# A change to a kernel

A Trainium2 kernel in raw Bass. Each change is traced through the code before it is run; then its result is given, and at the end why.

## The kernel

This version passes the check below. Lines that stand in the diff are not repeated here, as marked.

~~~python
from contextlib import ExitStack
import concourse.bass as bass
from concourse import mybir
F32 = mybir.dt.float32
F16 = mybir.dt.float16
BF16 = mybir.dt.bfloat16
I32 = mybir.dt.int32
U32 = mybir.dt.uint32
ALU = mybir.AluOpType
ACT = mybir.ActivationFunctionType
# ... lines 11 to 33 stand in the diff
    tiles = batch // P
# ... lines 35 to 60 stand in the diff
        def ps(name, shape):
            return ctx.enter_context(nc.psum_tensor(name, shape, F32))
        def sem(name):
# ... lines 64 to 85 stand in the diff
        w1 = sb("w1", [P, len(k1), n_h1])
        w2 = sb("w2", [P, m1, n_h2])
        w3 = sb("w3", [P, m2])
# ... lines 89 to 151 stand in the diff
        @block.gpsimd
# ... lines 153 to 254 stand in the diff
                    else:
# ... lines 256 to 437 stand in the diff
    from concourse import mybir
# ... lines 439 to 453 stand in the diff
~~~

## The check

Each version is built for the chip and then run in the instruction-level simulator with its race detector on. The run must end, and the outputs must be finite and agree with the reference within bounds. A version can fail by a data race, a semaphore race, a deadlock, NaN or inf, wrong values, a read of memory that it has not written, or a refusal by the build. The simulator fills memory that was never written with NaN and refuses most reads of bytes that still belong to an earlier tile.

## Change 1, to the kernel above

~~~diff
--- before.py
+++ after.py
@@ -11,23 +11,29 @@
 P = 128
 DMA = 16
 FEATURES = 27
-GROUP = 4
-LOOKED_UP = [range(0, 9, 3), range(14, 20, 3)]
-GATHERED = [range(1, 13, 3), range(2, 14, 3), range(9, 21, 3), range(13, 25, 3), range(23, 27), range(20, 22)]
-FIRST = ["u0", "u1", "u2", "g0", "u3", "g1", "u4", "g2", "g3", "u5", "u6", "g4"]
-LAST_LOOK_UP = 3
-KEEP_WARM = 10
-ONEHOT_ACT = (2, 3)
+D = 128
+LOOKED = [0, 3, 6, 9, 14, 17, 20, 21, 23]
+GATHERED = [[1, 2, 4, 5], [7, 8, 10, 11], [12, 13, 15, 16], [18, 19, 22], [24, 25, 26]]
+FEATURE_AT = [*LOOKED, *(f for group in GATHERED for f in group)]
+CHUNKS = 8
+VOCAB = P * CHUNKS
+N_LOOK = len(LOOKED)
+N_GATHER = FEATURES - N_LOOK
+GROUPS = len(GATHERED)
+RING = 2
 SIDE = FEATURES - 1
-PER_BANK = 16
-CHUNKS = 8
+QUARTERS = 4
+STEPS = 8
+ORDER = [
+    "T9", "D0.0", "D0.1", "D0.2", "D0.3", "T10", "Z0",
+    "D1.0", "V0", "D1.1", "H0", "D1.2", "I0", "D1.3", "Y0", "T11", "Z1", "T12", "V1", "T13", "H1", "T14", "I1",
+    "D2.0", "Y1", "D2.1", "D2.2", "D2.3", "T15", "Z2", "T16", "V2", "H2", "T17", "I2", "T18", "Y2", "T19",
+    "D3.0", "D3.1", "D3.2", "D3.3", "Z3", "V3", "H3", "I3", "Y3",
+]
 def pair_of(i):
     return i * (i - 1) // 2
-def span(group):
-    return slice(group[0], group[-1] + 1, group.step)
-def build(nc, dense_ctx, ids, tables, W_top1, b_top1, W_top2, b_top2, W_top3, y):
+def build(nc, dense_ctx, ids_rows, ids_look, tbl_look, tables, W_top1, b_top1, W_top2, b_top2, W_top3, y):
     batch, n_dense = dense_ctx.shape
-    d = tables[0].shape[1]
     n_in, n_h1 = W_top1.shape
     n_h2 = W_top2.shape[1]
     pairs = pair_of(FEATURES)
@@ -35,26 +41,11 @@
     k1 = [(k, min(P, n_in - k)) for k in range(0, n_in, P)]
     m1, m2 = n_h1 // P, n_h2 // P
     half1 = m1 // 2
-    zt_cut = len(k1) - 1
-    k_last = k1[-1][1]
-    rounds = P // PER_BANK
-    half_rounds = rounds // 2
-    assert m2 == 2 and d == P and n_in == pairs + n_dense
-    looked_groups = [*LOOKED_UP, GATHERED[-1]]
-    looked = [f for group in looked_groups for f in group]
-    gathered = [f for group in GATHERED for f in group]
-    n_look = len(looked) - len(GATHERED[-1])
-    assert sorted(looked[:n_look] + gathered) == list(range(FEATURES))
-    rows = tables[looked[0]].shape[0]
-    assert all(tables[f].shape[0] == rows for f in looked) and rows % CHUNKS == 0 and rows <= 2048
-    V = rows // CHUNKS
-    V16 = V // 16 * 16
-    dve_banks = (len(GATHERED) + 1) // 2
-    act_banks = len(GATHERED) // 2
-    n_tables = len(looked)
-    last_group = len(GATHERED) - 1
-    group_of = [g for g, group in enumerate(looked_groups) for _ in group]
-    place_of = [n for group in looked_groups for n in range(len(group))]
+    assert n_in == pairs + n_dense and m2 == 2 and m1 == 4 and tiles == 4
+    def turned_by_dve(n):
+        return n > N_LOOK and n % 2 == 0
+    def turned_before(n, dve):
+        return sum(turned_by_dve(x) == dve for x in range(n))
     with ExitStack() as ctx:
         def sb(name, shape, dt=F32):
             return ctx.enter_context(nc.sbuf_tensor(name, shape, dt))
@@ -64,22 +55,20 @@
             return ctx.enter_context(nc.semaphore(name))
         ident = sb("ident", [P, P])
         ident16 = sb("ident16", [P, P], F16)
-        vocab_col = sb("vocab_col", [V, CHUNKS], I32)
-        vocab = sb("vocab", [V, CHUNKS, P], F16)
+        vocab_col = sb("vocab_col", [P, CHUNKS], I32)
+        vocab = sb("vocab", [P, CHUNKS, P], F16)
         ids_all = sb("ids_all", [P, tiles, FEATURES], I32)
-        ids16 = sb("ids16", [P, n_tables, tiles], F16)
-        vocab_bias = sb("vocab_bias", [V, CHUNKS])
-        one = sb("one", [V, 1])
-        distance = sb("distance", [V, CHUNKS, P], F16)
-        ids_row = sb("ids_row", [V, n_tables, batch], F16)
-        onehot = sb("onehot", [V, n_tables, CHUNKS, P], BF16)
-        tbl = sb("tbl", [V, n_tables, CHUNKS, d])
-        rest = sb("rest", [V, n_tables, CHUNKS, d])
-        third = sb("third", [V, n_tables, CHUNKS, d], BF16)
-        X = sb("X", [P, 2, len(gathered), d])
-        ET = sb("ET", [P, P, FEATURES])
-        G = sb("G", [SIDE, SIDE, P])
-        Z = sb("Z", [P, n_in])
+        ids_l = sb("ids_l", [N_LOOK, batch], I32)
+        ids16 = sb("ids16", [N_LOOK, batch], F16)
+        ids_row = sb("ids_row", [P, N_LOOK, batch], F16)
+        tbl = sb("tbl", [P, N_LOOK, CHUNKS, D])
+        rest = sb("rest", [P, RING, CHUNKS, D])
+        third = sb("third", [P, RING, CHUNKS, D], BF16)
+        onehot = sb("onehot", [P, RING, CHUNKS, batch], BF16)
+        X = sb("X", [P, 2, N_GATHER, D])
+        ET = sb("ET", [P, (batch + 32) * FEATURES])
+        G = sb("G", [SIDE, 2, SIDE, P])
+        Z = sb("Z", [P, 2, n_in])
         ZT = sb("ZT", [P, len(k1), P])
         h1T = sb("h1T", [P, m1, P])
         h2T = sb("h2T", [P, m2, P])
@@ -89,63 +78,47 @@
         b1 = sb("b1", [P, m1])
         b2 = sb("b2", [P, m2])
         y_sb = sb("y_sb", [P, tiles])
-        ps_x = [ps(f"ps_x{i}", [P, GROUP, P]) for i in range(2)]
-        ps_l = [ps(f"ps_l{i}", [P, GROUP, P]) for i in range(2)]
-        ps_g = [ps(f"ps_g{i}", [P, GROUP, P]) for i in range(2)]
-        ps_m = [ps(f"ps_m{i}", [P, GROUP, P]) for i in range(2)]
-        ps_z = ps_m[0][:, :, :].rearrange("p a b -> p (a b)")
-        ps_zt = ps_m
-        ps_h1 = ps_g
-        ps_h2 = ps_m
-        ps_y = ps_g[0]
-        ps_look = [*ps_l, ps_x[last_group % 2]]
-        ps_ids = [*ps_x, *ps_l, *ps_g, ps_m[0]]
+        ps_l = [ps(f"ps_l{i}", [P, batch]) for i in range(2)]
+        ps_x = [ps(f"ps_x{i}", [P, 4, P]) for i in range(2)]
+        ps_g = [ps(f"ps_g{i}", [P, 512]) for i in range(2)]
+        ps_m = [ps(f"ps_m{i}", [P, 4, P]) for i in range(2)]
+        ps_ids = [*ps_g, *ps_l]
+        by_sample = ET[:, 0:batch * FEATURES].rearrange("d (b f) -> d b f", f=FEATURES)
         def high(x):
             return x.bitcast(BF16)[:, 1::2]
         ident_zero, ident_ready, ident16_ready = sem("ident_zero"), sem("ident_ready"), sem("ident16_ready")
         numbered, vocab_ready = sem("numbered"), sem("vocab_ready")
-        ids_in, ids16_ready = sem("ids_in"), sem("ids16_ready")
-        bias_ready = sem("bias_ready")
-        ids_spread = sem("ids_spread")
-        row_ready = sem("row_ready")
-        tbl_in = [sem(f"tbl_in{k}") for k in range(n_tables)]
-        rest_ready, third_ready = sem("rest_ready"), sem("third_ready")
-        onehot_ready = [sem(f"onehot_ready{k}") for k in range(n_tables)]
-        distance_ready = sem("distance_ready")
-        looked_up = [sem(f"looked_up{k}") for k in range(n_look)]
-        x_in = [[sem(f"x_in{b}{g}") for g in range(len(GATHERED))] for b in range(2)]
-        dense_in, w1_in, w2_in, small_in = sem("dense_in"), sem("w1_in"), sem("w2_in"), sem("small_in")
-        turned = [sem(f"turned{g}") for g in range(len(GATHERED))]
-        et_x = [sem("et_x_dve"), sem("et_x_act")]
-        et_l = [sem("et_l_dve"), sem("et_l_act")]
-        dots = sem("dots")
-        g_dve, g_act = sem("g_dve"), sem("g_act")
-        z_laid = sem("z_laid")
-        z_kept = sem("z_kept")
-        z_turned = sem("z_turned")
-        zt_dve, zt_act = sem("zt_dve"), sem("zt_act")
-        h1_done = sem("h1_done")
-        h1_dve, h1_act = sem("h1_dve"), sem("h1_act")
-        h2_done = sem("h2_done")
-        h2_dve, h2_act = sem("h2_dve"), sem("h2_act")
+        ids_in, look_in, ids16_ready = sem("ids_in"), sem("look_in"), sem("ids16_ready")
+        ids_spread, row_ready = sem("ids_spread"), sem("row_ready")
+        tbl_in = [sem(f"tbl_in{f}") for f in range(N_LOOK)]
+        rest_ready, third_ready, onehot_ready = sem("rest_ready"), sem("third_ready"), sem("onehot_ready")
+        looked_up, et_l = sem("looked_up"), sem("et_l")
+        edge_ready = sem("edge_ready")
+        x_in = [[sem(f"x_in{b}{g}") for g in range(GROUPS)] for b in range(2)]
+        turned = sem("turned")
+        et_x_dve, et_x_act = sem("et_x_dve"), sem("et_x_act")
+        dense_in, w1_in, w2_in, small_in = [sem("dense_in0"), sem("dense_in1")], sem("w1_in"), sem("w2_in"), sem("small_in")
+        dots, g_dve, g_act = sem("dots"), sem("g_dve"), sem("g_act")
+        z_laid, z_kept, z_turned, zt_kept = sem("z_laid"), sem("z_kept"), sem("z_turned"), sem("zt_kept")
+        h1_done, h1_dve, h1_act = sem("h1_done"), sem("h1_dve"), sem("h1_act")
+        h2_done, h2_dve, h2_act = sem("h2_done"), sem("h2_dve"), sem("h2_act")
         y_done, y_kept, y_out = sem("y_done"), sem("y_kept"), sem("y_out")
         dense_tiles = dense_ctx.rearrange("(p t) c -> t p c", t=tiles)
         block = ctx.enter_context(nc.Block())
         @block.sync
         def _(sp):
-            sp.dma_start(ids_all[:, :, :], ids.rearrange("(p t) f -> p t f", t=tiles)).then_inc(ids_in, DMA)
-            for k, f in enumerate(looked):
-                table = tables[f].rearrange("(v c) d -> v (c d)", c=CHUNKS)
-                to = tbl[:, k, :, :].rearrange("v c d -> v (c d)")
-                sp.dma_start(to[0:V16, :], table[0:V16, :]).then_inc(tbl_in[k], DMA)
-                sp.dma_start(to[V16:V, :], table[V16:V, :]).then_inc(tbl_in[k], DMA)
-            sp.dma_start(Z[:, pairs:n_in], dense_tiles[0, :, :]).then_inc(dense_in, DMA)
+            sp.dma_start(ids_all[:, :, :], ids_rows.rearrange("(p t) f -> p t f", t=tiles)).then_inc(ids_in, DMA)
+            sp.dma_start(ids_l[:, :], ids_look).then_inc(look_in, DMA)
+            for f in range(N_LOOK):
+                sp.dma_start(tbl[:, f, :, :].rearrange("v c d -> v (c d)"), tbl_look[f, :, :]).then_inc(tbl_in[f], DMA)
+            for t in range(2):
+                sp.dma_start(Z[:, t, pairs:n_in], dense_tiles[t, :, :]).then_inc(dense_in[t], DMA)
             for c, (k, kn) in enumerate(k1):
                 sp.dma_start(w1[0:kn, c, :], W_top1[k:k + kn, :]).then_inc(w1_in, DMA)
             sp.dma_start(w2[:, :, :], W_top2.rearrange("(c p) n -> p c n", p=P)).then_inc(w2_in, DMA)
-            with sp.Fori(1, tiles) as t:
-                sp.wait_ge(z_turned, t)
-                sp.dma_start(Z[:, pairs:n_in], dense_tiles[t, :, :]).then_inc(dense_in, DMA)
+            for t in range(2, tiles):
+                sp.wait_ge(z_turned, t - 1)
+                sp.dma_start(Z[:, t % 2, pairs:n_in], dense_tiles[t, :, :]).then_inc(dense_in[t % 2], DMA)
             sp.wait_ge(y_kept, tiles)
             sp.dma_start(y.rearrange("(p t) o -> p (t o)", t=tiles), y_sb[:, :]).then_inc(y_out, DMA)
             sp.wait_ge(y_out, DMA)
@@ -153,102 +126,105 @@
         def _(pool):
             pool.memset(ident[:, :], 0.0).then_inc(ident_zero, 1)
             pool.iota(vocab_col[:, :], pattern=[[1, CHUNKS]], base=0, channel_multiplier=CHUNKS).then_inc(numbered, 1)
-            pool.memset(one[:, :], 1.0).then_inc(numbered, 1)
             pool.wait_ge(ident_zero, 1)
             pool.affine_select(out=ident[:, :], in_=ident[:, :], compare_op=ALU.not_equal, fill=1.0,
                                base=0, pattern=[[-1, P]], channel_multiplier=1).then_inc(ident_ready, 1)
+            pool.memset(ET[:, batch * FEATURES:(batch + 1) * FEATURES], 0.0).then_inc(edge_ready, 1)
             pool.wait_ge(ids_in, DMA)
             for t in range(tiles):
-                q = 0
-                for g, group in enumerate(GATHERED if t else GATHERED[:-1]):
+                at = 0
+                for g, group in enumerate(GATHERED):
                     if t >= 2:
-                        pool.wait_ge(turned[g], t - 1)
+                        pool.wait_ge(turned, (t - 2) * GROUPS + g + 1)
                     for f in group:
                         pool.indirect_dma_start(
-                            out=X[:, t % 2, q, :], out_offset=None, in_=tables[f][:, :],
+                            out=X[:, t % 2, at, :], out_offset=None, in_=tables[f][:, :],
                             in_offset=bass.IndirectOffsetOnAxis(ap=ids_all[:, t, f:f + 1].bitcast(U32), axis=0),
                         ).then_inc(x_in[t % 2][g], DMA)
-                        q += 1
+                        at += 1
         @block.tensor
         def _(pe):
-            def look_up(k, half, t):
-                g, n = group_of[k], place_of[k]
-                if half == 0:
-                    if n == 0 and t:
-                        pe.wait_ge(et_l[g], t)
-                    if k == n_look:
-                        pe.wait_ge(et_x[last_group % 2], last_group // 2)
+            def spread_ids(f):
+                if f >= len(ps_ids):
+                    pe.wait_ge(row_ready, f - len(ps_ids) + 1)
+                pe.matmul(ps_ids[f % len(ps_ids)][:, 0:batch], ident16[0:N_LOOK, f:f + 1].to_broadcast([N_LOOK, P]),
+                          ids16[:, :], start=True, stop=True).then_inc(ids_spread, 1)
+            def look_up(f):
+                if f >= 2:
+                    pe.wait_ge(et_l, f - 1)
+                pe.wait_ge(third_ready, f + 1)
+                pe.wait_ge(onehot_ready, f + 1)
+                slot = f % RING
+                for c in range(CHUNKS):
+                    parts = (high(tbl[:, f, c, :]), high(rest[:, slot, c, :]), third[:, slot, c, :])
+                    for n, part in enumerate(parts):
+                        last = pe.matmul(ps_l[f % 2][:, :], part, onehot[:, slot, c, :],
+                                         start=(c == 0 and n == 0), stop=(c == CHUNKS - 1 and n == 2))
+                last.then_inc(looked_up, 1)
+            def turn(n):
+                t, g = divmod(n, GROUPS)
+                size = len(GATHERED[g])
+                at = sum(len(x) for x in GATHERED[:g])
+                pe.wait_ge(x_in[t % 2][g], (t // 2 + 1) * DMA * size)
+                if n >= 2:
+                    if turned_by_dve(n - 2):
+                        pe.wait_ge(et_x_dve, turned_before(n - 1, True))
+                    else:
+                        pe.wait_ge(et_x_act, turned_before(n - 1, False))
+                for x in range(size):
+                    last = pe.transpose(ps_x[n % 2][:, x, :], X[:, t % 2, at + x, :], ident[:, :])
+                last.then_inc(turned, 1)
+            def products(t, r):
+                e = t * QUARTERS + r
+                if r == 0:
                     if t == 0:
-                        pe.wait_ge(third_ready, k + 1)
-                    pe.wait_ge(onehot_ready[k], t + 1)
-                for c in range(half * CHUNKS // 2, (half + 1) * CHUNKS // 2):
-                    for part, values in enumerate((high(tbl[:, k, c, :]), high(rest[:, k, c, :]), third[:, k, c, :])):
-                        last = pe.matmul(ps_look[g][:, n, :], values, onehot[:, k, c, :],
-                                         start=(c == 0 and part == 0), stop=(c == CHUNKS - 1 and part == 2))
-                if half and k < n_look:
-                    last.then_inc(looked_up[k], 1)
-                elif half and k == n_tables - 1:
-                    last.then_inc(turned[last_group], 1)
-            def turn(g, t):
-                group = GATHERED[g]
-                q = sum(len(x) for x in GATHERED[:g])
-                loads = t // 2 + 1 if t % 2 or g < last_group else t // 2
-                pe.wait_ge(x_in[t % 2][g], loads * DMA * len(group))
-                before = t * (dve_banks, act_banks)[g % 2] + g // 2
-                if before:
-                    pe.wait_ge(et_x[g % 2], before)
-                for n in range(len(group)):
-                    last = pe.transpose(ps_x[g % 2][:, n, :], X[:, t % 2, q + n, :], ident[:, :])
-                last.then_inc(turned[g], 1)
-            def products(t):
-                todo = [(k, half) for k in range(n_look) for half in range(2)] if t + 1 < tiles else []
-                def look_up_next():
-                    if todo:
-                        look_up(*todo.pop(0), t + 1)
-                def fill_wait():
-                    look_up_next()
-                    if t + 1 == tiles:
-                        for _ in range(KEEP_WARM):
-                            pe.matmul(ps_l[0][:, 0, :], ident16[:, :], ident16[:, :], start=True, stop=True)
-                look_up_next()
-                pe.wait_ge(et_x[0], (t + 1) * dve_banks)
-                pe.wait_ge(et_x[1], (t + 1) * act_banks)
-                pe.wait_ge(et_l[0], t + 1)
-                pe.wait_ge(et_l[1], t + 1)
+                        pe.wait_ge(et_l, N_LOOK)
+                        pe.wait_ge(edge_ready, 1)
+                    pe.wait_ge(et_x_dve, turned_before((t + 1) * GROUPS, True))
+                    pe.wait_ge(et_x_act, turned_before((t + 1) * GROUPS, False))
+                if e >= 2:
+                    pe.wait_ge(g_dve, 2 * (e - 1))
+                    pe.wait_ge(g_act, 2 * (e - 1))
+                for n in range(STEPS):
+                    for h in range(2):
+                        first = (t * P + 64 * h + r * STEPS + n) * FEATURES
+                        two = ET[:, first:first + 64 * FEATURES].rearrange("d (s w) -> d s w", s=2)
+                        last = pe.matmul(ps_g[e % 2][64 * h:64 * h + 64, n * 2 * SIDE:(n + 1) * 2 * SIDE],
+                                         two[:, :, 0:32], two[:, :, 1:FEATURES], start=True, stop=True)
+                last.then_inc(dots, 1)
+            def lay(t):
+                pe.wait_ge(g_dve, 2 * QUARTERS * (t + 1))
+                pe.wait_ge(g_act, 2 * QUARTERS * (t + 1))
                 if t:
+                    pe.wait_ge(h2_act, t)
+                out = ps_m[0][:, :, :].rearrange("p a b -> p (a b)")
+                for i in range(1, FEATURES):
+                    last = pe.transpose(out[:, pair_of(i):pair_of(i + 1)], G[0:i, t % 2, i - 1, :], ident[0:i, 0:i])
+                last.then_inc(z_laid, 1)
+            def turn_z(t):
+                pe.wait_ge(z_kept, t + 1)
+                pe.wait_ge(dense_in[t % 2], (t // 2 + 1) * DMA)
+                if t:
+                    pe.wait_ge(h2_dve, t)
+                for c, (k, kn) in enumerate(k1):
+                    last = pe.transpose(ps_m[1][0:kn, c, :], Z[:, t % 2, k:k + kn], ident[:, :])
+                last.then_inc(z_turned, 1)
+            def first_layer(t):
+                pe.wait_ge(zt_kept, t + 1)
+                if t == 0:
+                    pe.wait_ge(w1_in, len(k1) * DMA)
+                else:
                     pe.wait_ge(y_kept, t)
-                for r in range(rounds):
-                    if r >= 2:
-                        pe.wait_ge((g_dve, g_act)[r % 2], t * half_rounds + r // 2)
-                    bank = ps_g[r % 2][:, :, :].rearrange("p a b -> p (a b)")
-                    for n in range(PER_BANK):
-                        p = r * PER_BANK + n
-                        last = pe.matmul(bank[0:SIDE, n * SIDE:(n + 1) * SIDE], ET[:, p, 0:SIDE],
-                                         ET[:, p, 1:FEATURES], start=True, stop=True)
-                    last.then_inc(dots, 1)
-                fill_wait()
-                pe.wait_ge(g_dve, (t + 1) * half_rounds)
-                pe.wait_ge(g_act, (t + 1) * half_rounds)
-                for i in range(1, FEATURES):
-                    last = pe.transpose(ps_z[:, pair_of(i):pair_of(i + 1)], G[0:i, i - 1, :], ident[0:i, 0:i])
-                last.then_inc(z_laid, 1)
-                fill_wait()
-                pe.wait_ge(z_kept, t + 1)
-                pe.wait_ge(dense_in, (t + 1) * DMA)
-                for c, (k, kn) in enumerate(k1):
-                    bank, slot = (ps_zt[0], c) if c < zt_cut else (ps_zt[1], 0)
-                    last = pe.transpose(bank[0:kn, slot, :], Z[:, k:k + kn], ident[:, :])
-                last.then_inc(z_turned, 1)
-                fill_wait()
-                pe.wait_ge(zt_dve, t + 1)
-                pe.wait_ge(zt_act, t + 1)
                 for m in range(m1):
                     for c, (k, kn) in enumerate(k1):
-                        last = pe.matmul(ps_h1[1 - m // half1][:, m % half1, :], w1[0:kn, c, m * P:(m + 1) * P],
-                                         ZT[0:kn, c, :], start=(c == 0), stop=(c == len(k1) - 1))
+                        last = pe.matmul(ps_l[m // half1][:, (m % half1) * P:(m % half1 + 1) * P],
+                                         w1[0:kn, c, m * P:(m + 1) * P], ZT[0:kn, c, :],
+                                         start=(c == 0), stop=(c == len(k1) - 1))
                     if m % half1 == half1 - 1:
                         last.then_inc(h1_done, 1)
-                look_up_next()
+            def second_layer(t):
+                if t == 0:
+                    pe.wait_ge(w2_in, DMA)
                 for half in range(2):
                     if half == 0:
                         pe.wait_ge(h1_act, (t + 1) * half1)
@@ -256,182 +232,175 @@
                         pe.wait_ge(h1_dve, (t + 1) * half1)
                     for m in range(m2):
                         for c in range(half * half1, (half + 1) * half1):
-                            last = pe.matmul(ps_h2[1 - m][:, 0, :], w2[:, c, m * P:(m + 1) * P], h1T[:, c, :],
+                            last = pe.matmul(ps_m[m][:, 0, :], w2[:, c, m * P:(m + 1) * P], h1T[:, c, :],
                                              start=(c == 0), stop=(c == m1 - 1))
                         if half:
                             last.then_inc(h2_done, 1)
-                look_up_next()
+            def third_layer(t):
+                if t == 0:
+                    pe.wait_ge(small_in, 3 * DMA)
                 pe.wait_ge(h2_act, t + 1)
                 pe.wait_ge(h2_dve, t + 1)
                 for c in range(m2):
-                    last = pe.matmul(ps_y[:, 0, 0:1], h2T[:, c, :], w3[:, c:c + 1],
-                                     start=(c == 0), stop=(c == m2 - 1))
+                    last = pe.matmul(ps_l[0][:, 0:1], h2T[:, c, :], w3[:, c:c + 1], start=(c == 0), stop=(c == m2 - 1))
                 last.then_inc(y_done, 1)
-                look_up_next()
-                return todo
             pe.wait_ge(ident16_ready, 1)
-            pe.wait_ge(ids16_ready, len(looked_groups))
-            for k in range(n_tables):
-                for t in range(tiles):
-                    last = pe.matmul(ps_ids[k][0:V, t, :], ids16[:, k, t:t + 1].to_broadcast([P, V]), ident16[:, :],
-                                     start=True, stop=True)
-                last.then_inc(ids_spread, 1)
-            pe.wait_ge(row_ready, n_tables)
+            pe.wait_ge(ids16_ready, 1)
+            for f in range(N_LOOK):
+                spread_ids(f)
+            pe.wait_ge(row_ready, N_LOOK)
             pe.wait_ge(ident_ready, 1)
-            for step in FIRST:
-                if step[0] == "u":
-                    look_up(int(step[1:]), 0, 0)
-                    look_up(int(step[1:]), 1, 0)
+            for f in range(N_LOOK):
+                look_up(f)
+                turn(f)
+            for step in ORDER:
+                stage, t, r = step[0], int(step[1:].split(".")[0]), int(step.split(".")[-1]) if "." in step else 0
+                if stage == "T":
+                    turn(t)
+                elif stage == "D":
+                    products(t, r)
+                elif stage == "Z":
+                    lay(t)
+                elif stage == "V":
+                    turn_z(t)
+                elif stage == "H":
+                    first_layer(t)
+                elif stage == "I":
+                    second_layer(t)
                 else:
-                    turn(int(step[1:]), 0)
-            pe.wait_ge(w1_in, len(k1) * DMA)
-            pe.wait_ge(w2_in, DMA)
-            pe.wait_ge(small_in, 3 * DMA)
-            left = products(0)
-            for t in range(1, tiles):
-                for g in range(len(GATHERED)):
-                    turn(g, t)
-                    share = -(-len(left) // (LAST_LOOK_UP - g + 1)) if 1 <= g <= LAST_LOOK_UP else 0
-                    for _ in range(share):
-                        look_up(*left.pop(0), t)
-                left = products(t)
-        def et_part(group, bank):
-            return ET[:, :, span(group)].rearrange("d p f -> d f p"), bank[:, 0:len(group), :]
-        def g_round(r):
-            to = G[:, :, r * PER_BANK:(r + 1) * PER_BANK].rearrange("j i p -> j p i")
-            bank = ps_g[r % 2][:, :, :].rearrange("p a b -> p (a b)")
-            return to, bank[0:SIDE, 0:PER_BANK * SIDE].rearrange("j (p i) -> j p i", i=SIDE)
+                    third_layer(t)
+        def et_part(n):
+            t, g = divmod(n, GROUPS)
+            size = len(GATHERED[g])
+            at = N_LOOK + sum(len(x) for x in GATHERED[:g])
+            to = by_sample[:, t * P:(t + 1) * P, at:at + size].rearrange("d p f -> d f p")
+            return to, ps_x[n % 2][:, 0:size, :]
+        def g_part(t, r, q):
+            to = G[:, t % 2, :, 32 * q + r * STEPS:32 * q + (r + 1) * STEPS].rearrange("j i p -> j p i")
+            bank = ps_g[(t * QUARTERS + r) % 2][32 * q:32 * q + SIDE, 0:STEPS * 2 * SIDE]
+            bank = bank.rearrange("j (p s i) -> j p s i", s=2, i=SIDE)
+            return to, bank[:, :, q % 2, :]
         @block.vector
         def _(dve):
-            def make_onehot(k, t):
-                shape = [V, CHUNKS, P]
-                mine = ids_row[:, k, bass.ds(t * P, P)].unsqueeze(1).to_broadcast(shape)
-                dve.tensor_tensor(onehot[:, k, :, :], mine, vocab[:, :, :], ALU.is_equal).then_inc(onehot_ready[k], 1)
-            def cut(k):
-                def flat(x):
-                    return x[:, k, :, :].rearrange("v c d -> v (c d)")
-                dve.wait_ge(tbl_in[k], 2 * DMA)
-                dve.tensor_tensor(flat(rest), flat(tbl), high(flat(tbl)), ALU.subtract).then_inc(rest_ready, 1)
-                dve.wait_ge(rest_ready, k + 1)
-                dve.tensor_tensor(flat(third), flat(rest), high(flat(rest)), ALU.subtract).then_inc(third_ready, 1)
-            def keep_looked_up(t):
-                dve.wait_ge(looked_up[len(LOOKED_UP[0]) - 1], t + 1)
-                dve.tensor_copy(*et_part(LOOKED_UP[0], ps_l[0])).then_inc(et_l[0], 1)
-            def keep_gathered(g, t):
-                dve.wait_ge(turned[g], t + 1)
-                dve.tensor_copy(*et_part(GATHERED[g], ps_x[0])).then_inc(et_x[0], 1)
-            def make_next_first(t):
-                dve.wait_ge(looked_up[0], t + 1)
-                make_onehot(0, t + 1)
-            def products(t, more):
-                for r in range(0, rounds, 2):
-                    dve.wait_ge(dots, t * rounds + (r + 1))
-                    dve.tensor_copy(*g_round(r)).then_inc(g_dve, 1)
-                    if more:
-                        for k in range(1 + (n_look - 1) * (r // 2) // half_rounds,
-                                       1 + (n_look - 1) * (r // 2 + 1) // half_rounds):
-                            dve.wait_ge(looked_up[k], t + 1)
-                            make_onehot(k, t + 1)
+            def cut(f):
+                def flat(x, at):
+                    return x[:, at, :, :].rearrange("v c d -> v (c d)")
+                slot = f % RING
+                dve.wait_ge(tbl_in[f], DMA)
+                if f >= RING:
+                    dve.wait_ge(looked_up, f - RING + 1)
+                dve.tensor_tensor(flat(rest, slot), flat(tbl, f), high(flat(tbl, f)), ALU.subtract).then_inc(rest_ready, 1)
+                dve.wait_ge(rest_ready, f + 1)
+                dve.tensor_tensor(flat(third, slot), flat(rest, slot), high(flat(rest, slot)), ALU.subtract) \
+                   .then_inc(third_ready, 1)
+            def make_onehot(f):
+                dve.wait_ge(row_ready, f + 1)
+                shape = [P, CHUNKS, tiles, P]
+                mine = ids_row[:, f, :].rearrange("v (t p) -> v t p", p=P).unsqueeze(1).to_broadcast(shape)
+                to = onehot[:, f % RING, :, :].rearrange("v c (t p) -> v c t p", p=P)
+                dve.tensor_tensor(to, mine, vocab[:, :, :].unsqueeze(2).to_broadcast(shape), ALU.is_equal) \
+                   .then_inc(onehot_ready, 1)
+            def keep_turned(n):
+                dve.wait_ge(turned, n + 1)
+                dve.tensor_copy(*et_part(n)).then_inc(et_x_dve, 1)
+            def keep_products(t, r):
+                dve.wait_ge(dots, t * QUARTERS + r + 1)
+                if r == 0 and t >= 2:
+                    dve.wait_ge(z_laid, t - 1)
+                for q in range(2):
+                    dve.tensor_copy(*g_part(t, r, q)).then_inc(g_dve, 1)
+            def keep_z(t):
                 dve.wait_ge(z_laid, t + 1)
-                dve.tensor_copy(Z[:, 0:pairs], ps_z[:, 0:pairs]).then_inc(z_kept, 1)
-                dve.wait_ge(z_turned, t + 1)
-                dve.tensor_copy(ZT[:, 0:zt_cut, :], ps_zt[0][:, 0:zt_cut, :]).then_inc(zt_dve, 1)
+                if t >= 2:
+                    dve.wait_ge(z_turned, t - 1)
+                dve.tensor_copy(Z[:, t % 2, 0:pairs], ps_m[0][:, :, :].rearrange("p a b -> p (a b)")[:, 0:pairs]) \
+                   .then_inc(z_kept, 1)
+            def keep_h1(t):
                 dve.wait_ge(h1_done, t * 2 + 2)
                 for m in range(half1, m1):
-                    dve.tensor_scalar(h1T[:, m, :], ps_h1[0][:, m - half1, :], b1[:, m:m + 1], 0.0, ALU.add, ALU.max) \
-                       .then_inc(h1_dve, 1)
+                    dve.tensor_scalar(h1T[:, m, :], ps_l[1][:, (m - half1) * P:(m - half1 + 1) * P], b1[:, m:m + 1], 0.0,
+                                      ALU.add, ALU.max).then_inc(h1_dve, 1)
+            def keep_h2(t):
                 dve.wait_ge(h2_done, t * m2 + 2)
-                dve.tensor_scalar(h2T[:, 1, :], ps_h2[0][:, 0, :], b2[:, 1:2], 0.0, ALU.add, ALU.max) \
-                   .then_inc(h2_dve, 1)
-                if more:
-                    keep_looked_up(t + 1)
+                dve.tensor_scalar(h2T[:, 1, :], ps_m[1][:, 0, :], b2[:, 1:2], 0.0, ALU.add, ALU.max).then_inc(h2_dve, 1)
+            def keep_y(t):
                 dve.wait_ge(y_done, t + 1)
-                dve.tensor_copy(y_sb[:, bass.ds(t, 1)], ps_y[:, 0, 0:1]).then_inc(y_kept, 1)
-            dve.wait_ge(ids_in, DMA)
-            k = 0
-            for group in looked_groups:
-                dve.tensor_copy(ids16[:, k:k + len(group), :],
-                                ids_all[:, :, span(group)].rearrange("p t f -> p f t")).then_inc(ids16_ready, 1)
-                k += len(group)
+                dve.tensor_copy(y_sb[:, t:t + 1], ps_l[0][:, 0:1]).then_inc(y_kept, 1)
             dve.wait_ge(ident_ready, 1)
             dve.tensor_copy(ident16[:, :], ident[:, :]).then_inc(ident16_ready, 1)
+            dve.wait_ge(look_in, DMA)
+            dve.tensor_copy(ids16[:, :], ids_l[:, :]).then_inc(ids16_ready, 1)
             dve.wait_ge(vocab_ready, 1)
-            for k in range(n_tables):
-                cut(k)
-                if k not in ONEHOT_ACT:
-                    dve.wait_ge(row_ready, k + 1)
-                    make_onehot(k, 0)
-            make_next_first(0)
+            for f in range(N_LOOK):
+                cut(f)
+                make_onehot(f)
             dve.wait_ge(small_in, 3 * DMA)
-            products(0, True)
-            with dve.Fori(1, tiles - 1) as t:
-                keep_gathered(0, t)
-                make_next_first(t)
-                for g in range(2, len(GATHERED), 2):
-                    keep_gathered(g, t)
-                products(t, True)
-            for g in range(0, len(GATHERED), 2):
-                keep_gathered(g, tiles - 1)
-            products(tiles - 1, False)
+            for step in ORDER:
+                stage, t, r = step[0], int(step[1:].split(".")[0]), int(step.split(".")[-1]) if "." in step else 0
+                if stage == "T":
+                    if turned_by_dve(t):
+                        keep_turned(t)
+                elif stage == "D":
+                    keep_products(t, r)
+                elif stage == "Z":
+                    keep_z(t)
+                elif stage == "H":
+                    keep_h1(t)
+                elif stage == "I":
+                    keep_h2(t)
+                elif stage == "Y":
+                    keep_y(t)
         @block.scalar
         def _(act):
-            def keep_looked_up(g, t):
-                act.wait_ge(looked_up[len(LOOKED_UP[0]) - 1 if g == 0 else n_look - 1], t + 1)
-                act.copy(*et_part(LOOKED_UP[g], ps_l[g])).then_inc(et_l[g], 1)
-            def keep_gathered(g, t):
-                act.wait_ge(turned[g], t + 1)
-                act.copy(*et_part(GATHERED[g], ps_x[g % 2])).then_inc(et_x[g % 2], 1)
-            def products(t):
-                for r in range(1, rounds, 2):
-                    act.wait_ge(dots, t * rounds + (r + 1))
-                    act.copy(*g_round(r)).then_inc(g_act, 1)
+            def keep_looked_up(f):
+                act.wait_ge(looked_up, f + 1)
+                act.copy(by_sample[:, :, f], ps_l[f % 2][:, :]).then_inc(et_l, 1)
+            def keep_turned(n):
+                act.wait_ge(turned, n + 1)
+                act.copy(*et_part(n)).then_inc(et_x_act, 1)
+            def keep_products(t, r):
+                act.wait_ge(dots, t * QUARTERS + r + 1)
+                if r == 0 and t >= 2:
+                    act.wait_ge(z_laid, t - 1)
+                for q in range(2, 4):
+                    act.copy(*g_part(t, r, q)).then_inc(g_act, 1)
+            def keep_zt(t):
                 act.wait_ge(z_turned, t + 1)
-                act.copy(ZT[0:k_last, zt_cut, :], ps_zt[1][0:k_last, 0, :]).then_inc(zt_act, 1)
+                act.copy(ZT[:, :, :], ps_m[1][:, 0:len(k1), :]).then_inc(zt_kept, 1)
+            def keep_h1(t):
                 act.wait_ge(h1_done, t * 2 + 1)
                 for m in range(half1):
-                    act.activation(h1T[:, m, :], ps_h1[1][:, m, :], ACT.Relu, bias=b1[:, m:m + 1]).then_inc(h1_act, 1)
+                    act.activation(h1T[:, m, :], ps_l[0][:, m * P:(m + 1) * P], ACT.Relu, bias=b1[:, m:m + 1]) \
+                       .then_inc(h1_act, 1)
+            def keep_h2(t):
                 act.wait_ge(h2_done, t * m2 + 1)
-                act.activation(h2T[:, 0, :], ps_h2[1][:, 0, :], ACT.Relu, bias=b2[:, 0:1]).then_inc(h2_act, 1)
-            act.wait_ge(numbered, 1)
-            act.copy(vocab_bias[:, :], vocab_col[:, :]).then_inc(bias_ready, 1)
-            act.copy(vocab[:, :, :], vocab_col[:, :].unsqueeze(2).to_broadcast([V, CHUNKS, P])).then_inc(vocab_ready, 1)
-            for k in range(n_tables):
-                act.wait_ge(ids_spread, k + 1)
-                act.copy(ids_row[:, k, :].rearrange("v (t p) -> v t p", p=P), ps_ids[k][0:V, :, :]) \
-                   .then_inc(row_ready, 1)
+                act.activation(h2T[:, 0, :], ps_m[0][:, 0, :], ACT.Relu, bias=b2[:, 0:1]).then_inc(h2_act, 1)
             with nc.allow_non_contiguous_dma(reason="biases and W_top3, one value per partition"):
                 act.dma_start(b1[:, :], b_top1.rearrange("(m p) -> p m", p=P)).then_inc(small_in, DMA)
                 act.dma_start(b2[:, :], b_top2.rearrange("(m p) -> p m", p=P)).then_inc(small_in, DMA)
                 act.dma_start(w3[:, :], W_top3.rearrange("(m p) o -> p (m o)", p=P)).then_inc(small_in, DMA)
-            act.wait_ge(bias_ready, 1)
-            act.wait_ge(numbered, 2)
-            for n, k in enumerate(ONEHOT_ACT):
-                if n == 0:
-                    act.wait_ge(row_ready, k + 1)
-                else:
-                    act.wait_ge(onehot_ready[ONEHOT_ACT[n - 1]], 1)
-                for c in range(CHUNKS):
-                    act.activation(distance[:, c, :], ids_row[:, k, 0:P], ACT.Abs, bias=vocab_bias[:, c:c + 1],
-                                   scale=-1.0).then_inc(distance_ready, 1)
-                act.wait_ge(distance_ready, (n + 1) * CHUNKS)
-                act.activation(onehot[:, k, :, :], distance[:, :, :], ACT.Relu, bias=one[:, :], scale=-1.0) \
-                   .then_inc(onehot_ready[k], 1)
-            for step in FIRST:
-                n = int(step[1:])
-                if step[0] == "g":
-                    keep_gathered(n, 0)
-                elif n == n_tables - 1:
-                    keep_gathered(last_group, 0)
-                elif n < n_look and place_of[n] == len(LOOKED_UP[group_of[n]]) - 1:
-                    keep_looked_up(group_of[n], 0)
+            act.wait_ge(numbered, 1)
+            act.copy(vocab[:, :, :], vocab_col[:, :].unsqueeze(2).to_broadcast([P, CHUNKS, P])).then_inc(vocab_ready, 1)
+            for f in range(N_LOOK):
+                act.wait_ge(ids_spread, f + 1)
+                act.copy(ids_row[:, f, :], ps_ids[f % len(ps_ids)][:, 0:batch]).then_inc(row_ready, 1)
+            for f in range(N_LOOK):
+                keep_looked_up(f)
+                keep_turned(f)
             act.wait_ge(small_in, 3 * DMA)
-            products(0)
-            with act.Fori(1, tiles) as t:
-                for g in range(1, len(GATHERED), 2):
-                    keep_gathered(g, t)
-                    if g == LAST_LOOK_UP:
-                        keep_looked_up(1, t)
-                products(t)
+            for step in ORDER:
+                stage, t, r = step[0], int(step[1:].split(".")[0]), int(step.split(".")[-1]) if "." in step else 0
+                if stage == "T":
+                    if not turned_by_dve(t):
+                        keep_turned(t)
+                elif stage == "D":
+                    keep_products(t, r)
+                elif stage == "V":
+                    keep_zt(t)
+                elif stage == "H":
+                    keep_h1(t)
+                elif stage == "I":
+                    keep_h2(t)
 def kernel(**inputs):
     import numpy as np
     import concourse.bacc as bacc
@@ -439,15 +408,33 @@
     from concourse.bass_utils import run_bass_kernel_spmd
     nc = bacc.Bacc("TRN2", target_bir_lowering=False, num_devices=1)
     arrays, aps = {}, {}
-    for name, value in inputs.items():
+    def give(name, value):
         value = np.ascontiguousarray(value)
         arrays[f"in_{name}"] = value
         aps[name] = nc.dram_tensor(f"in_{name}", value.shape, mybir.dt.from_np(value.dtype),
                                    kind="ExternalInput").ap()
-    batch = inputs["ids"].shape[0]
+        return aps[name]
+    ids = np.asarray(inputs["ids"])
+    batch = ids.shape[0]
+    tiles = batch // P
+    row_of = []
+    for i in range(FEATURES):
+        for j in range(i):
+            a, b = FEATURE_AT[i], FEATURE_AT[j]
+            row_of.append(pair_of(max(a, b)) + min(a, b))
+    W1 = np.asarray(inputs["W_top1"])
+    row_of.extend(range(len(row_of), W1.shape[0]))
+    looked = np.zeros((N_LOOK, VOCAB, D), np.float32)
+    for n, f in enumerate(LOOKED):
+        table = np.asarray(inputs[f"tbl_{f}"])
+        assert table.shape[0] <= VOCAB
+        looked[n, :table.shape[0]] = table
+    tables = {f: give(f"tbl_{f}", inputs[f"tbl_{f}"]) for group in GATHERED for f in group}
     y = nc.dram_tensor("out_y", (batch, 1), mybir.dt.float32, kind="ExternalOutput").ap()
-    tables = [aps[f"tbl_{f}"] for f in range(FEATURES)]
-    build(nc, aps["dense_ctx"], aps["ids"], tables, aps["W_top1"], aps["b_top1"], aps["W_top2"], aps["b_top2"],
-          aps["W_top3"], y)
+    build(nc, give("dense_ctx", inputs["dense_ctx"]), give("ids", ids),
+          give("ids_look", ids[:, LOOKED].reshape(P, tiles, N_LOOK).transpose(2, 1, 0).reshape(N_LOOK, batch)),
+          give("tbl_look", looked.reshape(N_LOOK, P, CHUNKS * D)), tables,
+          give("W_top1", W1[row_of]), give("b_top1", inputs["b_top1"]), give("W_top2", inputs["W_top2"]),
+          give("b_top2", inputs["b_top2"]), give("W_top3", inputs["W_top3"]), y)
     result = run_bass_kernel_spmd(nc, [arrays], core_ids=[0])
     return result.results[0]["out_y"]
~~~

### Trace

1. Hunks in order.
- Constants: nine looked-up tables, five gathered groups, RING=2, QUARTERS=4, STEPS=8, and one ORDER list.
- `build` head: new signature, asserts, and `turned_by_dve`.
- Buffers: `tbl` for nine tables, rings for `rest`, `third` and `onehot`, `ET` for the whole batch, double `G` and `Z`. PSUM is ps_l, ps_x, ps_g and ps_m, two banks each.
- Semaphores merged. SP loads changed, and the `V16` split is gone.
- Pool: edge memset into `ET`, and one `turned` semaphore.
- PE, DVE and ACT: new stage functions driven by ORDER. The ZT evacuation is now one ACT copy.
- Host: padded tables, permuted W_top1 rows, transposed ids.

2. Space. The large buffers in bytes per partition: ET 544*27*4=58752, tbl 36864, G 26624, X 18432, onehot 16384, ids_row 9216, rest 8192. With a narrow dense part the whole comes to about 198 KiB. The Trainium skill's SBUF page leaves about 208 KiB, so it fits. PSUM is eight tiles of 2 KiB, exactly eight banks.

3. Host order. `reshape(P, tiles, N_LOOK).transpose(2, 1, 0)` gives column t*128+p for row p*4+t, which matches ids_rows and `y`. Padded row v*8+c lands at partition v, chunk c, and the iota gives 8v+c. `row_of` maps (i,j) to pair_of(max)+min, the order the old lay used. Tables 9 and 23 are newly looked up. Their row counts are not printed, so the assert on 1024 rows cannot be judged.

4. Ids spread. K=9, `ident16[0:N_LOOK, f:f+1]` picks row f, output 128x512 fp32, one bank. f=4 reuses ps_g[0] after row_ready 1, and f=8 after row_ready 5. Ids under 1024 are exact in fp16. `row_ready` 9 frees ps_g and ps_l before their later use.

5. Rings. f=2: DVE waits looked_up 1, so look_up(0) has finished with slot 0 of rest, third and onehot. f=8 waits 7. PE look_up(2) waits et_l 1 for ps_l[0], and f=8 waits 7. `third` reads `rest` after `rest_ready` f+1. The one-hot operands have three free dims (8, 4, 128), with zero steps on the inputs only. Does the pair deadlock? PE f needs DVE f, and DVE f needs PE f-2, so no.

6. Gathers and turns. n=0..9 and odd n go to ACT, even n from 10 go to DVE. PE at n=12 waits et_x_dve turned_before(11, True)=1, which is n=10 kept. At n=10 it waits et_x_act 9, covering n=8. At n=19 it waits et_x_act turned_before(18, False)=14, covering n=17. Pool at t=2, g=0 waits turned 1; at t=3, g=4 it waits turned 10. x_in waits are full sums, 64 then 128 for size 4.

7. Products. t=0, r=0, n=0, h=0: first=0, stationary is samples 0 and 32, 32 wide each, so M=64; moving is 2x26=52 columns. The last n ends at column 416, inside the bank. Does the 32-wide read touch unwritten ET? Sample 511 reads positions 0..4 of sample 512, and Pool zeroed those 27 words, with `edge_ready` waited. Sample 127 reads sample 128's positions 0..4, all looked-up and covered by et_l 9. Later turns write positions 9 and up, so no overlap. The largest slice end is sample 543, within 544. D1 needs n<10 and T9 precedes it; D2 follows T14, D3 follows T19.

8. ps_g reuse. e=2 waits g_dve 2 and g_act 2, both copies of e=0; e=15 waits 28. DVE reads quadrants 0 and 1 while ACT reads 2 and 3 of the same bank. By the PSUM page, different quadrants of a bank may be accessed together. `g_part` for q picks rows 32q..32q+25 and column block q%2, the diagonal product of sample 32q+8r+n. G at t=2 waits z_laid 1 on both engines.

9. lay and turn_z. lay(1) waits h2_act 1, the last reader of ps_m[0]. turn_z(1) waits h2_dve 1, the last reader of ps_m[1]. Z slot 0 at t=2: DVE waits z_turned 1, and SP waits the same before its DMA. dense_in[0] is 16, then 32.

10. ZT. PE writes `ps_m[1][0:kn, c, :]` for each chunk. ACT reads `act.copy(ZT[:, :, :], ps_m[1][:, 0:len(k1), :])`, all 128 partitions of every slot. Is kn always 128? n_in=351+n_dense, and only a width such as 33 or 161 makes it a multiple of 128. The dense width is not printed, but the removed code named `k_last` and copied `ZT[0:k_last, zt_cut, :]` alone. With 13 dense columns, n_in=364, chunks 128, 128, 108, leaving partitions 108..127 of slot 2.

11. Did anything write those partitions earlier? ps_ids is now `[*ps_g, *ps_l]`, with no ps_m. lay uses ps_m[0]. second_layer writes ps_m[1] slot 0 only, after this copy at t=0. There is no memset of PSUM. So slot 2 beyond kn is never written, at t=0 or later. A transpose of a 108-column input writes 108 partitions; has_written bits on the rest of the quadrant carry no data. The copy therefore reads never-written PSUM at V0. First-layer matmuls use `ZT[0:kn, c, :]`, so the garbage would not reach `y`, but the read itself happens.

12. Tower. ps_l[0] is rewritten by H1 after y_kept 1, ps_l[1] after h1_dve 2. ps_m[0] and ps_m[1] hold separate open groups, so no start flag clears another's bits. h1T, h2T and ZT are rewritten after PE passed the reading stage: V1 follows H0, H1 follows I0, I1 follows Y0.

13. Deadlock. All three engines walk the same ORDER and wait only on earlier or same-stage counts. DVE's small_in 48 has its three DMAs issued at ACT's start.

14. Weighing. Synchronisation, layout and space close. What remains is the full-height ZT copy, met at the first V stage on every schedule if the last chunk is partial, as the removed `k_last` slice strongly suggests. The expected failure is a read of never-written PSUM. If the width happened to be a multiple of 128, the version would be expected to pass.

Verdict before the run: it reads memory that it has not written, or goes out of bounds (chance of passing: 36 in 100).

### Result

The version was refused by the build.

~~~text
AssertionError: matmul: the stationary operand (lhsT) lowers to [[14688, 128], [864, 2], [1, 32]], which must be a [K, M] pattern with exactly one free dimension (got 3 dims including the partition dim); slice or rearrange lhsT so its free dims merge (the compiler back end: "RHS AP can only have one free dimension")
  line 434, in kernel: build(nc, give("dense_ctx", inputs["dense_ctx"]), give("ids", ids),
  line 145, in build: @block.tensor
  line 261, in _: products(t, r)
  line 192, in products: last = pe.matmul(ps_g[e % 2][64 * h:64 * h + 64, n * 2 * SIDE:(n + 1) * 2 * SIDE],
~~~

## Trying a fix

The build refuses the stationary operand at the first `products` matmul. In its pattern, 14688 is one `ET` row, (512 + 32) * 27 words, over 128 partitions; 864 is 32 * 27, the distance between two samples, taken 2 times; 32 is each sample's width. A gap separates the two runs, so `two[:, :, 0:32]`, which the change introduced, cannot merge into one free dimension. Either `ET` must be laid out afresh or each sample must be loaded separately. Four 32-column matmuls per step, at output rows 32q, keep `ET`, `g_part` and all counts. No other printed stationary operand has this slip. Separately, the patch mends step 10's likely partial last `ZT` chunk: ACT copies only `kn` rows per chunk, and PE counts every copy.

~~~diff
--- before.py
+++ after.py
@@ -187,9 +187,10 @@
                     pe.wait_ge(g_act, 2 * (e - 1))
                 for n in range(STEPS):
-                    for h in range(2):
-                        first = (t * P + 64 * h + r * STEPS + n) * FEATURES
-                        two = ET[:, first:first + 64 * FEATURES].rearrange("d (s w) -> d s w", s=2)
-                        last = pe.matmul(ps_g[e % 2][64 * h:64 * h + 64, n * 2 * SIDE:(n + 1) * 2 * SIDE],
-                                         two[:, :, 0:32], two[:, :, 1:FEATURES], start=True, stop=True)
+                    for q in range(4):
+                        first = (t * P + 32 * q + r * STEPS + n) * FEATURES
+                        col = (2 * n + q % 2) * SIDE
+                        last = pe.matmul(ps_g[e % 2][32 * q:32 * q + 32, col:col + SIDE],
+                                         ET[:, first:first + 32], ET[:, first + 1:first + FEATURES],
+                                         start=True, stop=True)
                 last.then_inc(dots, 1)
             def lay(t):
@@ -211,5 +212,5 @@
                 last.then_inc(z_turned, 1)
             def first_layer(t):
-                pe.wait_ge(zt_kept, t + 1)
+                pe.wait_ge(zt_kept, (t + 1) * len(k1))
                 if t == 0:
                     pe.wait_ge(w1_in, len(k1) * DMA)
@@ -367,5 +368,6 @@
             def keep_zt(t):
                 act.wait_ge(z_turned, t + 1)
-                act.copy(ZT[:, :, :], ps_m[1][:, 0:len(k1), :]).then_inc(zt_kept, 1)
+                for c, (k, kn) in enumerate(k1):
+                    act.copy(ZT[0:kn, c, :], ps_m[1][0:kn, c, :]).then_inc(zt_kept, 1)
             def keep_h1(t):
                 act.wait_ge(h1_done, t * 2 + 1)
~~~

Both operands of the new matmul are contiguous slices with one free dimension. Sample t*128 + 32q + 8r + n lands in rows 32q and column block q%2, exactly where `g_part` reads. The last slice ends inside the zeroed edge. `dots` still rises once per quarter, and `zt_kept` rises `len(k1)` times per tile. The risks are the narrow outputs starting at partitions 32 and 96, and a later fault that the build refusal hid. Passing is more likely than not. Chance of passing: 73 in 100.

The patched version passed the check.

The run confirms that the patch cures the build's refusal: the patched version passed in the simulator, and was not run on a chip. It gives up pairing two samples in one matmul, so a quarter issues 32 matmuls where the change had 16. The `ZT` hunk, which splits the single ACT copy, was not tested alone. The cause calls 32 "each sample's width"; a sample has `FEATURES = 27` words, and the slice takes five more. The two ways out that the try names are not the only ones that the message's rule leaves: two neighbouring samples form one contiguous run of 54 words in `ET`, but the second would then land 27 output rows after the first, where `g_part` does not start a read.

## Why change 1 failed

The rule that decides the case comes from the message: the stationary operand of a matmul must be a `[K, M]` pattern with exactly one free dimension. The earlier kernel kept it by loading one sample per matmul, as `ET[:, p, 0:SIDE]`. The moving operand of the change also had two free dimensions, but the message does not object to it.

On a chip. The build refuses this version, so no program exists and nothing reaches a chip.

The trace in hindsight. Step 7 went wrong. It said "stationary is samples 0 and 32, 32 wide each, so M=64", and then tested coverage, widths, the slice end and the order of the turns, but not the form of the operand. It took for granted that a stationary operand may have two free dimensions. Step 5 counted the dimensions of the one-hot operands; step 7 did not do so for this matmul.

Steps 10 and 11 named a second fault, the full-height `ZT` copy over rows that the transpose leaves unwritten when the last chunk is partial. The build stopped before it could show, and the dense width is not printed. The patched version copies `kn` rows per chunk, so it cannot have that fault, but no run shows whether the fault was there. Step 14 ranked it first without having closed operand legality for the new matmul. Its last sentence, that the version would be expected to pass if the width were a multiple of 128, is false: the refused operand does not depend on the dense width.

To carry over. When a change gives a matmul a new stationary operand, write out its step and count pairs, and check that its free dimensions merge into one. Check this before checking which words are read.
